# A change to a kernel

A Trainium2 kernel in Tile for eight cores. Each change is traced through the code before it is run; then its result is given, and at the end why.

## The inputs

The reference program's inputs, by name, type and shape, before any split over the cores:

~~~text
x: bfloat16 [4, 384, 64, 64]
L0_conv_ln_w: bfloat16 [384]
L0_conv_ln_b: bfloat16 [384]
L0_conv_in_proj_w: bfloat16 [1536, 384]
L0_conv_conv_w: bfloat16 [768, 1, 4]
L0_conv_conv_b: bfloat16 [768]
L0_conv_x_proj_w: bfloat16 [56, 768]
L0_conv_dt_w: bfloat16 [768, 24]
L0_conv_dt_b: bfloat16 [768]
L0_conv_A_log: bfloat16 [768, 16]
L0_conv_D: bfloat16 [768]
L0_conv_out_proj_w: bfloat16 [384, 768]
L1_conv_w_qkv: bfloat16 [1152, 384]
L1_conv_b_qkv: bfloat16 [1152]
L1_conv_w_proj: bfloat16 [384, 384]
L1_conv_b_proj: bfloat16 [384]
L1_conv_rel_bias: bfloat16 [12, 7, 7]
~~~

## The kernel

This version passes the check below. Parts that the changes do not touch are left out, as marked.

~~~python
from concourse import mybir
import concourse.bass as bass
from concourse.kernels.custom_comms.operand import DstId, remote_transfer
from concourse.libnrt import (
    TRN2_NUM_CORES_PER_NODE as NODE,
    PhysicalAddress,
    get_dma_mask_from_physical,
    logical_to_physical_core_id,
)
from concourse.masks import make_identity
BF = mybir.dt.bfloat16
F32 = mybir.dt.float32
ALU = mybir.AluOpType
AF = mybir.ActivationFunctionType
AX = mybir.AxisListType
T = 512
NCH = 8
# ... lines 18 to 38 left out
def kernel(tc, ins, outs):
    nc = tc.nc
    out = outs[0]
    V, S, G, PE = nc.vector, nc.scalar, nc.gpsimd, nc.tensor
    pid = nc.partition_id()
    half = pid % 2
    RG = [list(range(8))]
# ... lines 46 to 48 left out
    def gather(buf, cuts):
        dst = buf[:, 1:8]
        with tc.collective(replica_groups=RG, shared_outs=[dst], sems=len(cuts) + 1) as c:
            passed = c.remote_sem_update_broadcast(c.sems[len(cuts)]).ins
            for arm in tc.SwitchCoreId([mybir.EngineType.Pool], n=arms):
# ... lines 54 to 67 left out
    def swap(dst, src):
        with tc.collective(replica_groups=RG, shared_outs=[dst], sems=2) as c:
            passed = c.remote_sem_update_broadcast(c.sems[1]).ins
            n = 0
            for arm in tc.SwitchCoreId([mybir.EngineType.Pool], n=arms):
# ... lines 73 to 84 left out
    cc_dram = [nc.dram_tensor(f"cc_dram{k}", [16, T], BF) for k in range(NCH)]
    dg_dram = [[nc.dram_tensor(f"dg_dram{k}_{q}", [128, 4, 4, 128], BF) for q in range(4)] for k in range(2)]
    bias_dram = [nc.dram_tensor(f"bias_dram{q}", [64, 12 * ks], BF) for q, ks in enumerate((14 * 14, 10 * 22))]
    v_dram = nc.dram_tensor("v_dram", [2660, 12 * 33], BF)
    with tc.sbuf_pool(name="const", bufs=1) as cp, tc.sbuf_pool(name="big", bufs=1) as bigp:
        ident = cp.tile([128, 128], BF, name="ident")
        make_identity(nc, ident[:])
# ... lines 92 to 95 left out
        R = bigp.tile([128, 3, 70, 64], BF, name="R")
        xp = bigp.tile([128, 3, 38, 70], BF, name="xp")
        XE = 27
        bm = [bigp.tile([128, 12, ks], BF, name=f"bm{q}") for q, ks in enumerate((196, 220))]
        def x_rows(r0, r1):
            for c in range(3):
                V.tensor_copy(xp[:, c, r0:r1, 3:67], R[:, c, bass.ds(half * 32 + r0, r1 - r0), :])
            for c in range(3):
                G.tensor_copy(xp[:, c, r0:r1, 0:3], xp[:, c, r0:r1, 3:4].to_broadcast([128, r1 - r0, 3]))
                G.tensor_copy(xp[:, c, r0:r1, 67:70], xp[:, c, r0:r1, 66:67].to_broadcast([128, r1 - r0, 3]))
        Gs = cp.tile([128, 3, 384], BF, name="Gs")
        wqT = cp.tile([128, 3, 1152], BF, name="wqT")
# ... lines 108 to 121 left out
        so2 = cp.tile([128, 3, 2], F32, name="so2")
        xsum = cp.tile([128, 3, NCH], F32, name="xsum")
        xsq = cp.tile([128, 3, NCH], F32, name="xsq")
# ... lines 125 to 135 left out
        def finish_stats(sp, pp, mean_e2, so):
            hl = sp.tile([128, 3, 2, 2], BF, name="hl")
            V.tensor_scalar(out=hl[:, :, 0, :], in0=mean_e2[:], scalar1=1.0 / 12.0, scalar2=None, op0=ALU.mult)
            V.scalar_tensor_tensor(out=hl[:, :, 1, :], in0=mean_e2[:], scalar=1.0 / 12.0, in1=hl[:, :, 0, :], op0=ALU.mult,
                                   op1=ALU.subtract)
            ps = pp.tile([128, 3, 2, 2], F32, tag="misc", name="gst")
            for m in range(3):
                for k in range(3):
                    PE.matmul(ps[:, m], lhsT=Gs[:, k, m * 128 : (m + 1) * 128], rhs=hl[:, k],
                              start=(k == 0), stop=(k == 2))
            g = sp.tile([128, 3, 2], F32, name="gstat")
            V.tensor_reduce(out=g[:], in_=ps[:].rearrange("p m s q -> p m q s"), axis=AX.X, op=ALU.add)
            v = sp.tile([128, 3], F32, name="gvar")
            V.scalar_tensor_tensor(out=v[:], in0=g[:, :, 0], scalar=-1.0, in1=g[:, :, 0], op0=ALU.mult, op1=ALU.mult)
            V.scalar_tensor_tensor(out=v[:], in0=g[:, :, 1], scalar=EPS, in1=v[:], op0=ALU.add, op1=ALU.add)
            G.tensor_tensor(out=so[:, :, 0], in0=v[:], in1=mhalf[:, 0:3], op=ALU.pow)
            V.scalar_tensor_tensor(out=so[:, :, 1], in0=g[:, :, 0], scalar=-1.0, in1=so[:, :, 0], op0=ALU.mult, op1=ALU.mult)
        with tc.sbuf_pool(name="prep", bufs=1) as wp, tc.psum_pool(name="prepps", bufs=2) as pp:
            wrow = wp.tile([128, 2, 3, 384], BF, name="wrow")
            wsrc = ins["L0_conv_in_proj_w"].rearrange("(j hh t p) c -> hh p j t c", j=2, hh=2, p=128)
            def load_x(ct, hf):
                nc.sync.dma_start(
                    out=R[:, ct, 3 + 32 * hf : 35 + 32 * hf, :],
# ... lines 159 to 191 left out
            def bn(ct, st, q):
                V.bn_stats(out=st[:, q, :], in_=R[:, ct, 3 + q * 8 : 11 + q * 8, :].rearrange("p a b -> p (a b)"))
            def aggr(st, n, dst):
                mv = wp.tile([128, 2], F32, tag="mv", bufs=2, name="mv")
                V.bn_aggr(out=mv[:], in_=st[:, 0:n])
                V.scalar_tensor_tensor(out=dst[:, 1:2], in0=mv[:, 0:1], scalar=mv[:, 0:1], in1=mv[:, 1:2],
                                       op0=ALU.mult, op1=ALU.add)
                V.tensor_copy(dst[:, 0:1], mv[:, 0:1])
            def act_squares(ct, r0, r1, slot):
                jk = wp.tile([128, 2048], BF, tag="jk", bufs=2, name="jk")
                S.activation(out=jk[:, 0 : (r1 - r0) * 64], in_=R[:, ct, 3 + r0 : 3 + r1, :], func=AF.Square,
                             accum_out=acc[:, 1, slot : slot + 1])
            def row_sums(ps, ct, q0, q1, lo, hi):
                for q in range(q0, q1):
                    PE.matmul(ps[:], lhsT=ident[:], rhs=R[:, ct, 3 + q * 8 : 11 + q * 8, :].rearrange("p a b -> p (a b)"),
                              start=(q == lo), stop=(q == hi - 1))
            def reduce_sums(ps, slot):
                jk = wp.tile([128, 2048], BF, tag="jk", bufs=2, name="jk")
                S.activation(out=jk[:, 0:512], in_=ps[:], func=AF.Identity, accum_out=acc[:, 0, slot : slot + 1])
            with tc.manual_schedule(engines={mybir.EngineType.DVE, mybir.EngineType.Activation, mybir.EngineType.Pool, mybir.EngineType.PE}):
                warm0 = wp.tile([128, 1], F32, name="warm0")
                S.activation(out=warm0[:], in_=mhalf[:, 0:1], func=AF.Exp)
# ... lines 214 to 223 left out
                for b in range(4):
                    G.tensor_copy(sel[:, b, :], ident[0:4, b : b + 1].to_broadcast([4, 128]))
# ... lines 226 to 244 left out
                def transposed(hf, copy):
                    for k in range(3):
                        ps = pp.tile([128, 768], BF, tag="tr", name="psT")
                        for i in range(3):
                            PE.transpose(ps[:, i * 128 : (i + 1) * 128], wrow[:, hf, i, k * 128 : (k + 1) * 128], ident[:])
                        copy(out=WTr[:, k, hf * 384 : (hf + 1) * 384], in_=ps[:, 0:384])
                        V.tensor_scalar(out=WT[:, k, hf * 384 : (hf + 1) * 384], in0=WTr[:, k, hf * 384 : (hf + 1) * 384],
                                        scalar1=lnwf[:, k : k + 1], scalar2=None, op0=ALU.mult)
# ... lines 253 to 260 left out
                S.activation(out=cmx[:], in_=pscm[:, 0:384], func=AF.Copy, scale=-1.0 / 384.0)
                for k in range(3):
                    G.tensor_tensor(out=WT[:, k, 0:384], in0=cmx[:], in1=WT[:, k, 0:384], op=ALU.add)
# ... lines 264 to 270 left out
                V.tensor_scalar(out=me2a[:], in0=me2a[:], scalar1=0.625, scalar2=None, op0=ALU.mult)
                V.tensor_tensor(out=acc[:, 1, 0:1], in0=acc[:, 1, 0:1], in1=acc[:, 1, 1:2], op=ALU.add)
                V.tensor_scalar(out=me1[:, 1, :], in0=acc[:, :, 0], scalar1=1.0 / 4096.0, scalar2=None, op0=ALU.mult)
                V.scalar_tensor_tensor(out=me1[:, 2, :], in0=acc[:, :, 2], scalar=1.0 / 4096.0, in1=me2a[:],
                                       op0=ALU.mult, op1=ALU.add)
                finish_stats(wp, pp, me1, so1)
# ... lines 277 to 280 left out
                S.activation(out=An[:], in_=al[:], func=AF.Exp)
                pscm = transposed(1, S.copy)
                V.tensor_scalar(out=cmz, in0=pscm[:, 0:384], scalar1=-1.0 / 384.0, scalar2=None, op0=ALU.mult)
# ... lines 284 to 289 left out
                V.tensor_scalar(out=An[:], in0=An[:], scalar1=-1.0, scalar2=None, op0=ALU.mult)
                ps = pp.tile([128, 768], BF, tag="tr", name="psT2")
                for dt in range(3):
                    PE.transpose(ps[:, dt * 64 : dt * 64 + 56], xprow[:, dt * 128 : (dt + 1) * 128], ident[0:56, 0:56])
# ... lines 294 to 298 left out
                for dt in range(3):
                    PE.transpose(ps[0:24, dt * 128 : (dt + 1) * 128], dtrow[:, dt, :], ident[:])
# ... lines 301 to 304 left out
        NJ = NCH * 48
        with (
# ... lines 307 to 310 left out
            tc.psum_pool(name="psb", bufs=2, reuse_waits="tile") as psbp,
            tc.psum_pool(name="psm", bufs=2, reuse_waits="tile") as psm,
        ):
            st = [dict() for _ in range(NCH)]
            dAs = []
            for m in range(NB):
                t = p1.tile([128, 2, T], BF, name=f"dA{m}")
                G.memset(t[:, :, 0:1], 0.0)
                dAs.append(t)
            sq_v = xpm[:, 5184 : 5184 + 3 * T].rearrange("p (c t) -> p c t", c=3)
            xdx_v = xpm[0:80, 6720 : 6720 + T]
            jk = xpm[:, 7232 : 7232 + T]
            def rows(k):
                return R[:, :, 3 + 8 * k : 11 + 8 * k, :].rearrange("p c a b -> p c (a b)")
            fill = []
            def mps(name, shape=None, dtype=F32):
                shape = shape or [128, T]
                if fill:
                    fill[0] += 1
                    if fill[0] % 2:
                        return psbp.tile(shape, dtype, tag="b", name=name)
                return psm.tile(shape, dtype, tag="m", name=name)
            def f_sq(k, ct):
                if ct == 0:
                    st[k]["sq"] = sq_v
                S.activation(out=st[k]["sq"][:, ct, :], in_=rows(k)[:, ct, :], func=AF.Square, scale=so1[:, ct, 0:1],
                             bias=so1[:, ct, 1:2])
            def f_stat(k):
# ... lines 339 to 341 left out
                for b in range(4):
                    tb = slice(b * 128, (b + 1) * 128)
                    for ct in range(3):
                        PE.matmul(ps[:, b, 0:2], lhsT=rows(k)[:, ct, tb], rhs=shl[:, ct, :], start=(ct == 0), stop=False)
                        PE.matmul(ps[:, b, 0:2], lhsT=ones[:], rhs=ohl[:, ct, :], start=False, stop=(ct == 2))
                    for ct in range(3):
                        PE.matmul(ps[:, b, 2:3], lhsT=d["sq"][:, ct, tb], rhs=ones[:, 0:1], start=(ct == 0), stop=(ct == 2))
            def f_var(k, q):
                d = st[k]
                if q == 0:
                    m = d["lnm"] = p2.tile([128, 4, 3], F32, tag="lnm", name="lnm")
                    V.tensor_scalar(out=m[:], in0=d["ps_stat"][:], scalar1=1.0 / 384.0, scalar2=None, op0=ALU.mult)
                    return
                m = d["lnm"]
                if q == 1:
                    V.tensor_tensor(out=m[:, :, 0], in0=m[:, :, 0], in1=m[:, :, 1], op=ALU.add)
                elif q == 2:
                    v = d["lnv"] = p2.tile([128, 4], F32, tag="lnv", name="lnv")
                    V.scalar_tensor_tensor(out=v[:], in0=m[:, :, 0], scalar=-1.0, in1=m[:, :, 0], op0=ALU.mult, op1=ALU.mult)
                else:
                    v = d["lnv"]
                    V.scalar_tensor_tensor(out=v[:], in0=m[:, :, 2], scalar=EPS, in1=v[:], op0=ALU.add, op1=ALU.add)
# ... lines 364 to 368 left out
            def f_rT(k):
                d = st[k]
                ps = mps("ps_rT", [4, 128], BF)
                PE.transpose(ps[:], d["lnr"][:], ident[:])
                d["ps_rT"] = ps
            def f_rTe(k, copy=None):
                d = st[k]
                r = p2.tile([4, 128], BF, tag="rT", name="rT")
                (copy or S.copy)(out=r[:], in_=d["ps_rT"][:])
# ... lines 378 to 384 left out
            def f_rb(k, copy=None):
                d = st[k]
                rb = p2.tile([128, T], BF, tag="rb", name="rb")
                (copy or S.copy)(out=rb[:], in_=d["ps_rb"][:])
# ... lines 389 to 395 left out
            def f_xr(k):
                d = st[k]
                xr = p2.tile([128, 3, T], BF, tag="xr", name="xr")
                V.tensor_tensor(out=xr[:], in0=rows(k), in1=d["rb"][:].unsqueeze(1).to_broadcast([128, 3, T]), op=ALU.mult)
                d["xr"] = xr
                xb = p2.tile([128, 3, T + 3], BF, tag="xb", name="xb")
# ... lines 402 to 404 left out
                else:
                    G.tensor_copy(xb[:, :, 0:3], st[k - 1]["xb"][:, :, T : T + 3])
# ... lines 407 to 413 left out
            def f_xbv(k, i):
                V.tensor_scalar(out=st[k]["xb"][:, i, 3 : T + 3], in0=st[k].pop(("in", i))[:], scalar1=wbias[:, i : i + 1],
                                scalar2=None, op0=ALU.add)
            def f_zv(k, i):
                d = st[k]
                if i == 0:
                    d["zs"] = p3.tile([128, 3, T], BF, tag="zs", bufs=3, name="zs")
                V.tensor_scalar(out=d["zs"][:, i, :], in0=d.pop(("in", 3 + i))[:], scalar1=wbias[:, 3 + i : 4 + i],
                                scalar2=None, op0=ALU.add)
            def f_zr(k, i):
                d = st[k]
                if i == 0:
                    d["zs"] = p3.tile([128, 3, T], BF, tag="zs", bufs=3, name="zs")
                S.activation(out=d["zs"][:, i, :], in_=d.pop(("in", 3 + i))[:], func=AF.Identity, bias=wbias[:, 3 + i : 4 + i])
            def f_zsv(k):
                zs = st[k]["zs"]
                S.activation(out=zs[:], in_=zs[:], func=AF.Silu)
            def f_xb(k, i):
                S.activation(out=st[k]["xb"][:, i, 3 : T + 3], in_=st[k].pop(("in", i))[:], func=AF.Identity,
                             bias=wbias[:, i : i + 1])
            def yps(m, name):
                return psy.tile([128, T], F32, tag=f"y{m % 2}", name=name)
            cv_turn = {(k + 2, 0): 3 * k for k in range(NCH)}
            cv_turn[1, 2] = 1
            def f_conv(k, i, m0=0, m1=4):
# ... lines 439 to 441 left out
                for kk in range(m0, m1):
                    PE.matmul(ps[:], lhsT=cwd[:, i, kk, :], rhs=st[k]["xb"][:, i, kk : kk + T], start=(kk == 0), stop=(kk == 3))
            def f_xc(k, i):
                d = st[k]
                if i == 0:
                    d["xc"] = p3.tile([128, 3, T], BF, tag="xc", bufs=3, name="xc")
                S.activation(out=d["xc"][:, i, :], in_=d.pop(("cv", i))[:], func=AF.Silu, bias=cb[:, i : i + 1])
# ... lines 449 to 453 left out
            def f_xd(k, copy=None):
                d = st[k]
                xd = p2.tile([80, T], BF, tag="xd", name="xd")
                d["xd"] = xd
                (copy or S.copy)(out=xd[:], in_=d["ps_xd"][0:80, :])
            def f_xsp(k):
                ps = mps("ps_xs")
                st[k]["ps_xs"] = ps
                for q, t in enumerate((st[k]["xd"], st[k]["xdx"])):
                    PE.matmul(ps[0:80, :], lhsT=ident[0:80, 0:80], rhs=t[:], start=(q == 0), stop=(q == 1))
            def f_xse(k):
                xs = p2.tile([80, T], BF, tag="xs", name="xs")
                st[k]["xs"] = xs
                S.copy(out=xs[:], in_=st[k]["ps_xs"][0:80, :])
# ... lines 468 to 470 left out
            def f_xs(k):
                xs = p2.tile([80, T], BF, tag="xs", name="xs")
                st[k]["xs"] = xs
                V.tensor_tensor(out=xs[:], in0=st[k]["xd"][:],
                                in1=st[k]["xdx"], op=ALU.add)
# ... lines 476 to 505 left out
            def f_loadC(k, q):
                Cb = p3.tile([128, 4, T], BF, tag="Cb", bufs=4, name="Cb")
                st[k]["Cb", q] = Cb
                nc.sync.dma_start(out=Cb[:], in_=cc_dram[k][4 * q : 4 * q + 4, :].unsqueeze(0).to_broadcast([128, 4, T]))
            def f_bTp():
                ps = mps("ps_bT", [128, 4, 80], BF)
                for b in range(4):
                    PE.transpose(ps[:, b, :], st[0]["xs"][:, b * 128 : (b + 1) * 128], ident[0:80, 0:80])
                st[0]["bT"] = ps
            def f_bT():
                bT = p1.tile([128, 2, 4], BF, name="bT")
                V.tensor_copy(bT[:], st[0].pop("bT")[:, :, 32:34].rearrange("p b n -> p n b"))
                V.tensor_tensor(out=st[0]["Dg", 0][:, 0:2], in0=ident[:].unsqueeze(1).unsqueeze(1).to_broadcast([128, 2, 4, 128]),
                                in1=bT[:].unsqueeze(3).to_broadcast([128, 2, 4, 128]), op=ALU.mult)
# ... lines 520 to 523 left out
            def f_sp(k, i):
                d = st[k]
                if i == 0:
                    d["dt"] = p2.tile([128, 3, T], BF, tag="dt", name="dtt")
                S.activation(out=d["dt"][:, i, :], in_=d.pop(("dtp", i))[:], func=AF.Softplus, bias=dtb[:, i : i + 1])
                d["sp"] = i + 1
            def f_u(k, i=None):
# ... lines 531 to 534 left out
                V.tensor_tensor(out=d["u"][:, c], in0=d["dt"][:, c], in1=d["xc"][:, c], op=ALU.mult)
            def f_utp(k, i):
# ... lines 537 to 541 left out
                for b in range(4):
                    PE.transpose(ps[:, b, :], d["u"][:, i, b * 128 : (b + 1) * 128], ident[:])
            def f_ut(k, i, copy=None):
                d = st[k]
                (copy or S.copy)(out=d["uT"][:, i], in_=d.pop(("utp", i))[:])
            def f_a0p(k):
                d = st[k]
                t = p1.tile([128, 3, NS], F32, tag="a0p", name="a0p")
                G.tensor_tensor(out=t[:], in0=An[:], in1=d["dt"][:, :, 0:1].to_broadcast([128, 3, NS]), op=ALU.mult)
                d["a0p"] = t
            def f_a0(k):
                d = st[k]
                t = p2.tile([128, 3, NS], F32, tag="a0", name="a0")
                S.activation(out=t[:], in_=d["a0p"][:], func=AF.Exp)
                d["a0"] = t
            def f_ah(k, i):
                d = st[k]
                t = p3.tile([128, NS], BF, tag="ah", name="ah")
                G.tensor_tensor(out=t[:], in0=d["a0"][:, i, :], in1=carry[:, i, :], op=ALU.mult)
                d["ah", i] = t
            def f_yz(k, i):
                d = st[k]
                d["yz"] = d["ys"]
                V.tensor_tensor(out=d["yz"][:, i, :], in0=d["y"][i][:], in1=d["zs"][:, i, :], op=ALU.mult)
            def f_yzs(k, i):
                d = st[k]
                V.tensor_tensor(out=d["ys"][:, i, :], in0=d["ys"][:, i, :], in1=d["zs"][:, i, :], op=ALU.mult)
            def f_ye(k, i):
                d = st[k]
                if i == 0:
                    d["ys"] = p1.tile([128, 3, T], BF, tag="ys", name="ys")
                S.copy(out=d["ys"][:, i, :], in_=d["y"][i][:])
            def f_yz3(k):
                d = st[k]
                d["yz"] = d["ys"]
                V.tensor_tensor(out=d["yz"][:], in0=d["ys"][:], in1=d["zs"][:], op=ALU.mult)
# ... lines 578 to 583 left out
            def f_own(k, c):
                d = st[k]
                if c == 0:
                    d["own"] = p1.tile([128, 3, T], BF, tag="own", name="own")
                S.copy(out=d["own"][:, c, :], in_=d.pop(("op", c))[:])
            def f_pox(k):
                pt = p1.tile([128, 3, T], BF, tag="pt", name="pt")
                st[k]["pt"] = pt
                swap(pt[:], st[k]["own"][:])
            def f_resp(k, c):
                d = st[k]
                ps = mps("ps_r")
                d["rp", c] = ps
                PE.matmul(ps[:], lhsT=ident[:], rhs=d["own"][:, c, :], start=True, stop=False)
                PE.matmul(ps[:], lhsT=ident[:], rhs=rows(k)[:, c, :], start=False, stop=False)
                PE.matmul(ps[:], lhsT=ident[:], rhs=d["pt"][:, c, :], start=False, stop=True)
# ... lines 600 to 610 stand in the diff
            def where(j):
                return j // 48, j % 48 // 16, j % 16
            def e_exp(j):
                k, i, n = where(j)
                S.activation(out=dAs[j // 2 % NB][:, j % 2, 1:T], in_=st[k]["dt"][:, i, 1:T], func=AF.Exp, scale=An[:, i, n : n + 1])
            def e_b(j):
                k, i, n = where(j)
                d = st[k]
                if j % 2 == 0:
                    bps[j // 2] = psbp.tile([128, 2, T], F32, tag="b", name="b_ps")
                t = bps[j // 2][:, j % 2, :]
                thin = not any(f.__name__ in PE_SIDE for f, _ in ev.get(j - 2, ()))
                for b in ((1, 2) if thin else ()) + (1, 2, 3, 0):
                    PE.matmul(t[:, b * 128 : (b + 1) * 128], lhsT=d["uT"][:, i, b, :], rhs=d["Dg", n // 4][:, n % 4, b, :],
                              start=True, stop=(b > 0 or k == 0))
                if k > 0:
                    PE.matmul(t[:, 0:1], lhsT=ident[:], rhs=d["ah", i][:, n : n + 1], start=False, stop=True)
            def e_scan(j):
                k, i, n = where(j)
                if n % 4 == 0:
                    hs[k, i, n // 4] = p3.tile([128, 4, T], BF, tag="h", bufs=5, name="h")
                V.tensor_tensor_scan(out=hs[k, i, n // 4][:, n % 4 : n % 4 + 2, :].rearrange("p a t -> p (a t)"),
                                     data0=dAs[j // 2 % NB][:].rearrange("p a t -> p (a t)"),
                                     data1=bps.pop(j // 2)[:].rearrange("p a t -> p (a t)"), initial=0.0,
                                     op0=ALU.mult, op1=ALU.add)
            def e_hc(j, m, eng):
# ... lines 637 to 639 left out
                if k < NCH - 1:
                    G.tensor_copy(carry[:, i, n + 1 - m : n + 1], h[:, sl, T - 1])
                eng.tensor_tensor(out=h[:, sl, :], in0=h[:, sl, :], in1=st[k]["Cb", n // 4][:, sl, :], op=ALU.mult)
# ... lines 643 to 646 left out
            def e_y(k, i, n):
                PE.matmul(st[k]["y"][i][:], lhsT=ident[:], rhs=hs[k, i, n // 4][:, n % 4, :], start=False, stop=(n == NS - 1))
# ... lines 649 to 653 left out
            def unit(f, p, i, a, m):
                at(a, f, p, i, 0, m)
                at(a + 1, f, p, i, m, 4)
# ... lines 657 to 663 left out
            def place_pre1(b0, p):
# ... lines 665 to 669 left out
                for i in range(3):
                    unit(f_inp, p, i, b0 + 16 + 2 * i, 2)
                    at(b0 + 18 + 2 * i, f_xb, p, i)
                    unit(f_inp, p, 3 + i, b0 + 22 + 2 * i, 2)
                    at(b0 + 24 + 2 * i, f_zr, p, i)
                at(b0 + 31, f_zsv, p)
                for i in range(3):
                    unit(f_conv, p, i, b0 + (29, 31, 32)[i], (2, 3, 2)[i])
# ... lines 678 to 691 left out
            for k in range(NCH):
                b0 = 48 * k
                for i in range(3):
                    at(b0 + 16 * i + (10 if (k, i) == (0, 2) else 6), f_dx, k, i)
                    if (k, i) != (NCH - 1, 2):
                        at(y_slot(k, i, NS - 1) + 1, f_ye, k, i)
                    if k == NCH - 1 and i < 2:
                        at(y_slot(k, i, NS - 1) + 2, f_yzs, k, i)
                if k > 0:
                    p = k - 1
                    for i in range(3):
                        at(b0 + 10 + 2 * i, f_op, p, i)
                        at(b0 + 11 + 2 * i, f_own, p, i)
                        r0 = b0 + (50 if p < NCH - 2 else 40) + 3 * i
                        at(r0, f_resp, p, i)
                        at(r0 + 1, f_res, p, i)
                    at(b0 + 9, f_yz3, p)
                    at(b0 + 20, f_pox, p)
                    if k + 1 < NCH:
                        at(b0 + 7, f_xs, k + 1)
                        at(b0 + 8, f_bc, k + 1)
                        if k + 2 < NCH:
                            place_pre1(b0, k + 2)
                        place_pre2(b0, k + 1, b0 + 39, 2)
                    if k + 2 < NCH:
                        place_front(b0 + (2 if k == 1 else 0), k + 2)
            place_front(9, 2)
            for i in range(3):
                unit(f_conv, 1, i, 5 + 2 * i, 2)
# ... lines 721 to 726 left out
            for i in range(3):
                unit(f_inp, 0, 3 + i, 13 + 2 * i, 2)
                at(15 + 2 * i, f_zv, 0, i)
                unit(f_inp, 1, 3 + i, 19 + 2 * i, 2)
# ... lines 731 to 735 left out
            def f_edge():
                for c in range(3):
                    G.tensor_copy(R[:, c, 0:3, :], R[:, c, 3:4, :].to_broadcast([128, 3, 64]))
# ... lines 739 to 747 left out
            for k in range(1, NCH):
# ... lines 749 to 754 left out
            def f_wl(nm, src, pool, tag):
                t = pool.tile([128, 3 if tag == "xr" else 4, T], BF, tag=tag, bufs={"h": 5, "xr": 2}[tag], name="stg")
                nc.sync.dma_start(out=t[:, 0:3, 0:384], in_=src.rearrange("(t p) c -> p t c", p=128))
                stg[nm] = t
            def f_wt(nm, k):
                ps = mps("ps_w", [128, 384], BF)
                stg[nm, k] = ps
                for i in range(3):
                    PE.transpose(ps[:, i * 128 : (i + 1) * 128], stg[nm][:, i, k * 128 : (k + 1) * 128], ident[:])
            def f_wc(nm, k, copy=None):
                (copy or S.copy)(out=wdst[nm](k), in_=stg.pop((nm, k))[:])
            wqkv = ins["L1_conv_w_qkv"]
            wdst = {
                "op": lambda k: opT[:, k, :],
                "q": lambda k: wqT[:, k, 0:384],
                "k": lambda k: wqT[:, k, 384:768],
                "v": lambda k: wqT[:, k, 768:1152],
# ... lines 772 to 776 left out
            w0 = 48 * (NCH - 1)
# ... lines 778 to 802 left out
            def preload(func):
                S.activation(out=warm[:], in_=mhalf[:, 0:1], func=func)
            ACT_NS = {"f_sq": 707, "f_xb": 571, "f_xc": 571, "f_zr": 571, "f_zsv": 1560, "f_sp": 571, "f_own": 478, "f_ye": 478,
                      "f_xd": 478, "f_ut": 478, "f_res": 1150, "f_rb": 478, "f_rTe": 160, "f_a0": 133, "f_wc": 371}
# ... lines 807 to 815 left out
            bursts = [(11, 13), (36, 44)] + [(48 * k + 28, 48 * k + 35) for k in range(1, NCH - 1)]
# ... lines 817 to 826 left out
            with tc.manual_schedule():
                def dummy(n):
                    ps = psbp.tile([128, T], F32, tag="b", name="warm_ps")
                    for _ in range(n):
                        PE.matmul(ps[:], lhsT=ident[:], rhs=rows(0)[:, 0, :], start=True, stop=True)
# ... lines 832 to 842 left out
                for ct in range(3):
                    V.tensor_scalar(out=WT[:, ct, 0:384], in0=WT[:, ct, 0:384], scalar1=so1[:, ct, 0:1], scalar2=None,
                                    op0=ALU.mult)
# ... lines 846 to 856 left out
                for k in range(3):
                    G.tensor_tensor(out=WT[:, k, 384:768], in0=cmz, in1=WT[:, k, 384:768], op=ALU.add)
                for dt in range(3):
                    for k in range(4):
                        V.tensor_scalar(out=cwd[:, dt, k, :], in0=ident[:], scalar1=cwf[:, dt, k : k + 1], scalar2=None,
                                        op0=ALU.mult)
# ... lines 863 to 865 left out
                for dt in range(3):
                    V.tensor_scalar(out=Dd[:, dt, :], in0=ident[:], scalar1=Dvf[:, dt : dt + 1], scalar2=None, op0=ALU.mult)
# ... lines 868 to 878 left out
                for ct in range(3):
                    V.tensor_scalar(out=WT[:, ct, 384:768], in0=WT[:, ct, 384:768], scalar1=so1[:, ct, 0:1], scalar2=None,
                                    op0=ALU.mult)
# ... lines 882 to 919 left out
                for k in range(NCH):
# ... lines 921 to 939 left out
                    for args in summed.get(s, ()):
                        e_y(*args)
                    for f, args in ev.get(s, ()):
                        f(*args)
                        act_take(f.__name__)
                        clock["dve"] += DVE_NS.get(f.__name__, 0)
                    if s < NJ:
                        exps(s + int(lead.get(s, 3)))
                        if s >= 0 and lead[s] > 0:
                            exps(s + LA, clock["dve"] - 800)
                p = NCH - 1
                f_yz(p, 2)
                for i in range(3):
                    f_op(p, i)
# ... lines 954 to 962 stand in the diff
            tc.sbuf_pool(name="a3", bufs=3) as a3,
            tc.psum_pool(name="pS", bufs=4) as pS,
            tc.psum_pool(name="pT", bufs=1) as pT,
            tc.psum_pool(name="pO", bufs=1) as pO,
            tc.psum_pool(name="pM", bufs=2) as pM,
        ):
            vts = []
            for i in range(3):
                t = a1.tile([128, 12, 33], BF, name=f"vt{i}")
                G.memset(t[:, :, 32:33], 1.0)
                vts.append(t)
# ... lines 974 to 991 stand in the diff
            def q_bias():
                psq = pM.tile([128, 512], F32, tag="m", name="psq")
                for i in (0, 1, 2, 6, 7, 8):
                    for k in range(3):
                        PE.matmul(psq[:, i : i + 1], lhsT=wqT[:, k, i * 128 : (i + 1) * 128], rhs=o2b[:, k : k + 1],
                                  start=(k == 0), stop=(k == 2))
                V.tensor_tensor(out=bq[:], in0=psq[:, 0:3], in1=bqkv[:, 0:3], op=ALU.add)
                V.tensor_scalar(out=bq[:], in0=bq[:], scalar1=SC, scalar2=None, op0=ALU.mult)
                bvb = a1.tile([128, 3], BF, name="bvb")
                V.tensor_tensor(out=bvb[:], in0=psq[:, 6:9], in1=bqkv[:, 6:9], op=ALU.add)
                return bvb
            def p_bias(bvb):
                psp = pM.tile([128, 512], F32, tag="m", name="psp")
                for i in range(3):
# ... lines 1006 to 1008 left out
                V.tensor_tensor(out=bp[:], in0=psp[:, 0:3], in1=bproj[:], op=ALU.add)
            K = a1.tile([128, 3, 38, 70], BF, name="K")
# ... lines 1011 to 1024 left out
            def bank(spare, name):
                return pS.tile([128, 512], F32, tag="S", name=name) if spare else pM.tile([128, 512], F32, tag="m", name=name)
            def v_blk(i, spare=False):
                m = min(128, 2660 - i * 128)
                ps = bank(spare, "psV")
                for k in range(3):
                    PE.matmul(ps[0:m, 0:384], lhsT=xpf[:, k, i * 128 : i * 128 + m], rhs=wqs[:, k, 768:1152],
                              start=(k == 0), stop=(k == 2))
                yield
                t = vts[i % 3]
                S.copy(out=t[0:m, :, 0:32], in_=ps[0:m, 0:384].rearrange("p (h c) -> p h c", c=32))
                nc.sync.dma_start(out=v_dram[i * 128 : i * 128 + m, :], in_=t[0:m].rearrange("p h c -> p (h c)"))
            def q_blk(bi, i, spare=False):
                r0, QR, QC = bands[bi]
                nt = 32 // QC
                if i == 0:
                    ctx["Q", bi] = a2.tile([128, 3, nt, 2, 64], BF, tag="Q", name="Q")
                ps = bank(spare, "psQ")
                for k in range(3):
                    PE.matmul(ps[:, 0 : QR * 64], lhsT=wqs[:, k, i * 128 : (i + 1) * 128],
                              rhs=xp[:, k, 3 + r0 : 3 + r0 + QR, 3:67], start=(k == 0), stop=(k == 2))
                yield
                pv = ps[:, 0 : QR * 64].rearrange("p (a c s b) -> p a c s b", c=nt, s=2, b=QC)
                for ab in range(2):
                    o = ctx["Q", bi][:, i, :, ab, :].rearrange("p c (a b) -> p a c b", b=QC)
                    V.tensor_scalar(out=o, in0=pv[:, :, :, ab, :], scalar1=SC, scalar2=bq[:, i : i + 1], op0=ALU.mult,
                                    op1=ALU.add)
            def k_blk(i, k0, nk, spare=False):
                ps = bank(spare, "psK")
                for k in range(3):
                    PE.matmul(ps[:, 0 : nk * 70], lhsT=wqs[:, k, 384 + i * 128 : 384 + (i + 1) * 128],
# ... lines 1056 to 1062 stand in the diff
            def v_win(bi, t):
                r0, QR, QC = bands[bi]
                KR, KC = (QR + 6) // 2, QC + 6
                Vw = a3.tile([128, 2, 2, 12, 33], BF, tag="Vw", name="Vw")
                ctx["Vw", bi, t] = Vw
                for ab in range(2):
                    for j in range(2):
                        off = ((r0 + KR * j) * 70 + t * 2 * QC + QC * ab) * VE
                        src = bass.AP(tensor=vflat.tensor, offset=vflat.offset + off,
                                      ap=[[70 * VE, KR], [VE, KC], [1, VE]])
                        nc.sync.dma_start(out=Vw[0 : KR * KC, ab, j].rearrange("p h c -> p (h c)"), in_=src)
            def stage_s(u):
                bi, t, g = groups[u]
                r0, QR, QC = bands[bi]
                KR, KC = QR + 6, QC + 6
                Qt = ctx["Q", bi]
                out = []
                for hh in range(4):
                    pb = 32 * hh
                    ps = pS.tile([128, KR * KC], F32, tag="S", name="psS")
                    for ab in range(2):
                        c0 = t * 2 * QC + QC * ab
                        PE.matmul(ps[64 * ab : 64 * ab + 64, :], lhsT=Qt[pb : pb + 32, g, t, ab, :],
                                  rhs=K[pb : pb + 32, g, r0 : r0 + KR, c0 : c0 + KC], start=True, stop=True)
                    out.append(ps)
                ctx["S", u] = out
            def stage_e(u):
                bi, t, g = groups[u]
                r0, QR, QC = bands[bi]
                ks = (QR + 6) * (QC + 6)
                bmt = bm[0 if QR == 8 else 1]
                P = a3.tile([128, 4, ks], BF, tag="P", name="P")
                sn = a2.tile([128, 4, ks], F32, tag="sn", name="sn")
                nm = a3.tile([128, 4], F32, tag="nm", name="nm")
                ctx["P", u] = P
                for hh, ps in enumerate(ctx.pop(("S", u))):
                    V.tensor_tensor_reduce(out=sn[:, hh, :], in0=ps[:], in1=bmt[:, g * 4 + hh, :], scale=-1.0,
                                           scalar=3.0e38, op0=ALU.add, op1=ALU.min, accum_out=nm[:, hh : hh + 1])
                    S.activation(out=P[:, hh, :], in_=sn[:, hh, :], func=AF.Exp, scale=-1.0, bias=nm[:, hh : hh + 1])
            def stage_t(u):
# ... lines 1103 to 1105 left out
                P = ctx.pop(("P", u))
                pt_ps = pT.tile([128, 4, 2, 128], BF, tag="pt", name="pt_ps")
                for hh in range(4):
                    for j in range(2):
                        for _ in range(2 if hh < 2 and not units.get(u + 1) else 1):
                            PE.transpose(pt_ps[0:kh, hh, j, :], P[:, hh, j * kh : (j + 1) * kh], ident[:])
                ctx["pt", u] = pt_ps
            def stage_c(u):
# ... lines 1114 to 1118 left out
                V.tensor_copy(PTt[0:kh], ctx.pop(("pt", u))[0:kh])
            def stage_v(u):
# ... lines 1121 to 1123 left out
                PTt = ctx.pop(("PT", u))
# ... lines 1125 to 1134 left out
            def norm(bi, t):
                O = ctx.pop("O")
# ... lines 1137 to 1139 left out
                V.tensor_tensor(out=On[:].rearrange("p (h c) -> p h c", c=32), in0=O[:, :, 0:32],
                                in1=ri[:].unsqueeze(2).to_broadcast([128, 12, 32]), op=ALU.mult)
                ctx["On", bi, t] = On
            def o_tr(bi, t):
                On = ctx.pop(("On", bi, t))
                po_ps = pM.tile([128, 3, 128], BF, tag="m", name="po_ps")
                for k in range(3):
                    PE.transpose(po_ps[:, k, :], On[:, k * 128 : (k + 1) * 128], ident[:])
# ... lines 1148 to 1150 left out
                S.copy(out=ctx["OT", bi][:, :, t, :], in_=po_ps[:])
            Rf = R[:].rearrange("p c a b -> p (c a b)")
            def proj(bi, c):
# ... lines 1154 to 1163 left out
                ps = pM.tile([128, 512], F32, tag="m", name="psF")
# ... lines 1165 to 1169 left out
                if last:
                    PE.matmul(ps[:, 0:N], lhsT=ident[:], rhs=xr, start=False, stop=True)
                yield
                fin = ctx["ev", bi][:, 0, c, :]
                S.activation(out=fin, in_=ps[:, 0:N], func=AF.Identity, bias=bp[:, c : c + 1])
                if not last:
                    fin = fin.rearrange("p (a b) -> p a b", b=64)
                    G.tensor_tensor(out=fin, in0=fin, in1=xr, op=ALU.add)
                if c == 2:
                    send(bi)
            Rf = R[:].rearrange("p c a b -> p (c a b)")
# ... lines 1181 to 1184 left out
            def store(bi):
                r0, QR, QC = bands[bi]
                ev = ctx.pop(("ev", bi))
                for arm in tc.SwitchCoreId([mybir.EngineType.SP], n=arms):
                    if arm.logical % 8 == 0:
                        for sl in cuts(bi):
                            for b in range(4):
                                for h in range(2) if sl.stop - sl.start > 1 else (slice(0, 2),):
                                    rows = out[b, 128 * sl.start : 128 * sl.stop].rearrange("(t p) (h a) b -> p h t a b", p=128, h=2)
                                    if isinstance(h, slice):
                                        nc.sync.dma_start(
                                            out=rows[:, :, 0, r0 : r0 + QR, :].rearrange("p h a b -> p h (a b)"),
                                            in_=ev[:, 2 * b : 2 * b + 2, sl.start],
                                        )
                                    else:
                                        nc.sync.dma_start(
                                            out=rows[:, h, :, r0 : r0 + QR, :].rearrange("p t a b -> p t (a b)"),
# ... lines 1202 to 1206 left out
            def v_range(bi):
                k0, nk = new_rows(bi)
                return range(0 if bi == 0 else (k0 * 70 + 127) // 128, min(21, ((k0 + nk) * 70 + 127) // 128))
            NU = len(groups)
            early, units = {}, {}
            pend = []
            def flush(n):
                while len(pend) > n:
                    for _ in pend.pop(0):
                        pass
            def unit(gen, room=1):
                flush(room)
                next(gen)
                pend.append(gen)
# ... lines 1221 to 1238 left out
            for bi in range(1, len(bands)):
                u0, u1 = first[bi - 1], first[bi]
                k0, nk = new_rows(bi)
                queue += [(0, u1 - 5, 1152, v_blk, (i,)) for i in v_range(bi)]
                queue += [(0, u1 - 2, 840, k_blk, (i, r, 4)) for i in range(3) for r in range(k0, k0 + nk, 4)]
                queue += [(u0, u1 - 2, 192 * bands[bi][1], q_blk, (bi, i)) for i in range(3)]
            end = first[len(bands) - 1] - 1
            mean = (sum(n[2] for n in queue) + sum(load.get(u, 0) for u in range(end))) / end
            for u in range(end):
                while queue:
                    ready = [n for n in queue if n[0] <= u]
                    due = [n for n in queue if n[1] <= u]
                    behind = sum(load.get(v, 0) for v in range(u + 1)) - mean * (u + 1)
                    if due:
                        n = due[0]
                    elif ready and behind + ready[0][2] / 2 <= 0 and load.get(u, 0) < 1.5 * mean:
                        n = ready[0]
                    else:
                        break
# ... lines 1258 to 1283 stand in the diff
                        stage_c(u - 1)
                    if 0 <= u - 2 < NU:
                        stage_v(u - 2)
# ... lines 1287 to 1293 stand in the diff
class _Tagged:
    def __init__(self, pool, tag):
        self.pool, self.tag = pool, tag
    def tile(self, shape, dtype, tag=None, name=None):
        return self.pool.tile(shape, dtype, tag=self.tag, name=name)
~~~

## The check

Each version is built for the chip and then run in the instruction-level simulator with its race detector on. The run must end, and the outputs must be finite and agree with the reference within bounds. A version can fail by a data race, a semaphore race, a deadlock, NaN or inf, wrong values, a read of memory that it has not written, or a refusal by the build. The simulator fills memory that was never written with NaN and refuses most reads of bytes that still belong to an earlier tile. Tile gives a tile its slot at its first write; tiles of one tag take their slots in the order in which the code first writes them, while other ready work may be reordered; a deadlock over slots is found when the kernel is built. The race detector takes semaphore waits and drains, with what follows from them, as order. Queue order serves between TensorE's matmuls and transposes, except in the row-tile case below; on another engine it does not order a compute instruction's write after an earlier compute instruction's read, whatever the distance. It also counts as data races, when nothing orders them, two engines on one PSUM bank and 32-partition quadrant, reads included; two matmuls from different row tiles of one tiling mode into one bank and quadrant; and two Pool instructions in which different Q7 cores both read or both write the same 16 partitions, the cores being counted from each operand's start partition. A wait on an engine's compute instruction covers its earlier compute instructions. Most reads of SBUF or PSUM bytes last written under another tensor's name are refused, padding included.

## Change 1, to the kernel above

~~~diff
--- before.py
+++ after.py
@@ -600,11 +600,7 @@
             def f_res(k, c):
                 ps = st[k].pop(("rp", c))
                 S.activation(out=rows(k)[:, c, :], in_=ps[:], func=AF.Identity, accum_out=xsum[:, c, k : k + 1])
-                if k < NCH - 1:
-                    S.activation(out=jk, in_=ps[:], func=AF.Square, accum_out=xsq[:, c, k : k + 1])
-                else:
-                    V.tensor_tensor_reduce(out=jk, in0=ps[:], in1=rows(k)[:, c, :], scale=1.0, scalar=0.0, op0=ALU.mult,
-                                           op1=ALU.add, accum_out=xsq[:, c, k : k + 1])
+                S.activation(out=jk, in_=ps[:], func=AF.Square, accum_out=xsq[:, c, k : k + 1])
             bps, hs = {}, {}
             PE_SIDE = {"f_in1", "f_inp", "f_conv", "f_op", "f_resp", "f_dtp", "f_xdp", "f_rbp", "f_dx", "f_stat"}
             ev = {}
@@ -954,9 +950,23 @@
                     f_own(p, i)
                 f_pox(p)
                 x_rows(0, XE)
+                d = st[p]
+                tb = [psbp.tile([128, 2, T], F32, tag="b", name="ps_r") for _ in range(2)]
+                rp = [tb[0][:, 0, :], tb[0][:, 1, :], tb[1][:, 0, :]]
                 for c in range(3):
-                    f_resp(p, c)
-                    f_res(p, c)
+                    PE.matmul(rp[c], lhsT=ident[:], rhs=d["own"][:, c, :], start=True, stop=False)
+                    PE.matmul(rp[c], lhsT=ident[:], rhs=rows(p)[:, c, :], start=False, stop=False)
+                ps = psm.tile([128, T], F32, tag="m", name="warm_ps")
+                for _ in range(3):
+                    PE.matmul(ps[:], lhsT=ident[:], rhs=rows(0)[:, 0, :], start=True, stop=True)
+                for c in range(3):
+                    PE.matmul(rp[c], lhsT=ident[:], rhs=d["pt"][:, c, :], start=False, stop=True)
+                    S.activation(out=rows(p)[:, c, :], in_=rp[c], func=AF.Identity, accum_out=xsum[:, c, p : p + 1])
+                    V.tensor_tensor_reduce(out=jk, in0=rp[c], in1=rows(p)[:, c, :], scale=1.0, scalar=0.0, op0=ALU.mult,
+                                           op1=ALU.add, accum_out=xsq[:, c, p : p + 1])
+                ps = psm.tile([128, T], F32, tag="m", name="warm_ps")
+                for _ in range(4):
+                    PE.matmul(ps[:], lhsT=ident[:], rhs=rows(0)[:, 0, :], start=True, stop=True)
         with (
             tc.sbuf_pool(name="a1", bufs=1) as a1,
             tc.sbuf_pool(name="a2", bufs=2) as a2,
@@ -974,18 +984,22 @@
             for c in range(3):
                 G.tensor_copy(R[:, c, 67:70, :], R[:, c, 66:67, :].to_broadcast([128, 3, 64]))
             me2 = a1.tile([128, 3, 2], F32, name="me2")
-            V.tensor_reduce(out=me2[:, :, 0], in_=xsum[:], axis=AX.X, op=ALU.add)
-            V.tensor_reduce(out=me2[:, :, 1], in_=xsq[:], axis=AX.X, op=ALU.add)
-            V.tensor_scalar(out=me2[:], in0=me2[:], scalar1=1.0 / 4096.0, scalar2=None, op0=ALU.mult)
-            finish_stats(a1, _Tagged(pM, "m"), me2, so2)
-            x_rows(XE, 38)
             wqs = a1.tile([128, 3, 1152], BF, name="wqs")
-            for o, n in ((768, 384), (0, 768)):
-                for k in range(3):
-                    V.tensor_scalar(out=wqs[:, k, o : o + n], in0=wqT[:, k, o : o + n], scalar1=so2[:, k, 0:1], scalar2=None,
-                                    op0=ALU.mult)
             o2b = a1.tile([128, 3], BF, name="o2b")
-            V.tensor_copy(o2b[:], so2[:, :, 1])
+            with tc.manual_schedule(engines={mybir.EngineType.PE, mybir.EngineType.DVE, mybir.EngineType.Activation}):
+                V.tensor_reduce(out=me2[:, :, 0], in_=xsum[:], axis=AX.X, op=ALU.add)
+                V.tensor_reduce(out=me2[:, :, 1], in_=xsq[:], axis=AX.X, op=ALU.add)
+                V.tensor_scalar(out=me2[:], in0=me2[:], scalar1=1.0 / 4096.0, scalar2=None, op0=ALU.mult)
+                finish_stats(a1, _Tagged(pM, "m"), me2, so2)
+                ps = pM.tile([128, 512], F32, tag="m", name="warm_ps")
+                for _ in range(6):
+                    PE.matmul(ps[:], lhsT=ident[:], rhs=R[:, 0, 3:11, :], start=True, stop=True)
+                V.tensor_copy(o2b[:], so2[:, :, 1])
+                for o, n in ((0, 768), (768, 384)):
+                    for k in range(3):
+                        V.tensor_scalar(out=wqs[:, k, o : o + n], in0=wqT[:, k, o : o + n], scalar1=so2[:, k, 0:1],
+                                        scalar2=None, op0=ALU.mult)
+                x_rows(XE, 38)
             SC = 32.0 ** -0.5
             bq = a1.tile([128, 3], F32, name="bq")
             bp = a1.tile([128, 3], F32, name="bp")
@@ -1056,7 +1070,7 @@
                               rhs=xp[:, k, k0 : k0 + nk, :], start=(k == 0), stop=(k == 2))
                 yield
                 o, src = K[:, i, k0 : k0 + nk, :], ps[:, 0 : nk * 70].rearrange("p (a b) -> p a b", b=70)
-                if spare:
+                if spare and i == 0:
                     V.tensor_copy(o, src)
                 else:
                     S.copy(out=o, in_=src)
@@ -1258,26 +1272,34 @@
                     queue.remove(n)
                     place(u, n[3], *n[4], w=n[2])
             with tc.manual_schedule(engines={mybir.EngineType.PE, mybir.EngineType.DVE, mybir.EngineType.Activation}):
-                for i in v_range(0):
-                    unit(v_blk(i, True), 3)
-                unit(k_blk(0, 0, 7, True), 3)
-                unit(k_blk(0, 7, 7, True), 3)
                 bvb = q_bias()
-                unit(q_blk(0, 0, True), 3)
-                for i in (1, 2):
-                    unit(k_blk(i, 0, 7, True), 3)
-                    unit(k_blk(i, 7, 7, True), 3)
-                    unit(q_blk(0, i, True), 3)
+                vs = list(v_range(0))
+                def kq(i):
+                    unit(k_blk(i, 0, 7, i < 2))
+                    unit(k_blk(i, 7, 7, i < 2))
+                    unit(q_blk(0, i, i < 2))
+                def vv(n):
+                    for _ in range(n):
+                        unit(v_blk(vs.pop(0)))
+                kq(0)
+                vv(3)
+                stage_s(0)
+                stage_e(0)
+                vv(2)
+                kq(1)
+                vv(3)
+                stage_s(1)
+                vv(len(vs))
+                kq(2)
                 flush(0)
                 v_win(0, 0)
-                stage_s(0)
                 for u in range(max(max(early), max(units)) + 2):
                     flush(0)
                     if u == 1:
                         p_bias(bvb)
                     for f, args in early.get(u, ()):
                         f(*args)
-                    if u < NU:
+                    if 0 < u < NU:
                         stage_e(u)
                     if 0 <= u - 1 < NU:
                         stage_t(u - 1)
@@ -1287,7 +1309,7 @@
                     here = units.get(u, ())
                     for f, args in here[:1]:
                         unit(f(*args))
-                    if u + 1 < NU:
+                    if 0 < u < NU - 1:
                         stage_s(u + 1)
                     for f, args in here[1:]:
                         unit(f(*args))
~~~

### Trace

1. Hunks in order.
 - `f_res`: the branch for the last chunk goes; Square on ScalarE always fills `xsq`.
 - Tail of chunk 7: `f_resp`/`f_res` become inline code on two `psbp` tiles of tag "b" (`rp[0..2]`), plus two `psm` "m" `warm_ps` tiles.
 - Statistics: moved into a `manual_schedule` for PE, DVE and Activation; one more pM "m" `warm_ps`; the `wqs` column order is swapped; `x_rows(XE, 38)` comes after `wqs`.
 - `k_blk`: VectorE evacuates only when `spare and i == 0`.
 - Attention prologue: `q_bias` first, `kq`/`vv` interleaved with `stage_s(0)`, `stage_e(0)`, `stage_s(1)`; pending room falls from 3 to 1.
 - Loop: `stage_e` for `0 < u < NU`, `stage_s(u + 1)` for `0 < u < NU - 1`.

2. Does any chunk lose its sums? The loop over k places `f_res` for p = k-1 = 0..6, each writing `xsum[:, c, p]` and `xsq[:, c, p]`. Chunk 7 is written by the inline code with `p = NCH - 1`. All eight columns exist before `V.tensor_reduce(... in_=xsq[:])`.

3. Banks of `rp`. A `[128, 2, T]` F32 tile has 4096 bytes per partition, two banks. `rp[0]` and `rp[1]` are the two banks of `tb[0]`; `rp[2]` is the first of `tb[1]`. Three groups stay open while later ones start, and the Trainium skill's PSUM page says a start clears bits over the whole bank it targets. Each start has its own bank, so no partial sum is lost. The `warm_ps` matmuls go to `psm`, a different pool. The final `start=False, stop=True` therefore adds as intended. `tb[1][:, 1, :]` is neither written nor read.

4. Slots there. Two "b" tiles with `bufs=2`: the earlier "b" tiles are the `bps` ones, consumed by `e_scan`, and possibly `mps` ones. The last `bps` tiles are read by `e_scan` before this, so both slots come free without anything later on PE. `psm` gets two further tiles with two slots, each needing only earlier evacuations. No cycle.

5. Orders on `rows(p)`. PE reads `rows(p)[:, c, :]` in the second matmul; ScalarE overwrites it after reading `rp[c]`, which needs the later `pt` matmul of that c. A wait on that matmul covers the earlier PE reads. VectorE then reads `rows(p)[:, c, :]` and `rp[c]`, so it follows ScalarE's write: the two engines are not on that bank together. While VectorE reads `rp[0]`, PE may write `rp[1]`, another bank. `tensor_tensor_reduce` has one PSUM and one SBUF input, within the one-PSUM-input rule.

6. Does `x_rows(0, XE)` meet this? It reads R rows up to 32 + 27 = 59 exclusive; `rows(7)` is 59..66. Disjoint. `jk` is `xpm[:, 7232:7744]`. If xpm is a flat view of xp (its definition is left out), xp channel 2 rows 0..26 end at 5320 + 1890 = 7210, below 7232. `x_rows(XE, 38)` rewrites those bytes later; the VectorE writes are tracked accesses to the same tile, and the move only makes them later.

7. Warm matmuls: `rhs=rows(0)[:, 0, :]` has 512 columns; `R[:, 0, 3:11, :]` is 8 x 64 = 512 into `ps[:]` of 512 columns, the form `q_blk` also uses. R rows 3..10 hold data since load and `f_res`. Their outputs are never read, so nothing depends on the values.

8. Statistics block. The pM "m" tiles are `gst`, `warm_ps`, then `psq` in `q_bias`, with two slots. `psq` takes the slot of `gst` after its `tensor_reduce`. VectorE order: the reduces, the `finish_stats` operations, a wait for the Pool `pow` into `so[:, :, 0]`, then `so2[:, :, 1]`, `o2b`, six `wqs` pieces, `x_rows`. Pool's `pow` needs only `v` and `mhalf`, both produced earlier on VectorE. The pieces 0..767 and 768..1151 cover all 1152 columns. The Pool edge copies in `x_rows` follow VectorE's copies by dependency; every Pool operand there starts at partition 0.

9. Are K and Q evacuated in issue order before `stage_s(0)`? `unit` calls `flush(1)`, then `next`, so at most two are pending. `kq(0)` leaves k(7) and q0 pending. `vv(3)`: the first v flushes k(7), the second flushes q0, the third flushes v0; v1 and v2 remain. So the `K[:, 0, 0:14]` and `Q[:, 0]` writes have been traced before `stage_s(0)` reads rows 0..13 (QR = 8, KR = 14). The group list is left out; one `norm` per (bi, t) over 12 heads, with `g * 4 + hh`, points to g innermost, hence g = 0 then 1.

10. Next trip. `vv(2)` flushes v1, v2 and leaves v3, v4. `kq(1)` leaves k(7) and q1; `vv(3)` flushes both, leaving v6, v7. `stage_s(1)` has its K and Q. If `new_rows(0)` is (0, 14), as the two seven-row calls suggest, the range is (980 + 127)//128 = 8 blocks: 3 + 2 + 3 = 8, and `vv(len(vs))` is `vv(0)`. `kq(2)` uses pM; `flush(0)` finishes all before `v_win(0, 0)` and before `stage_s(2)` at u = 1.

11. Deadlock over "S" (four slots)? The sequence is 3 for `kq(0)`, 4 for `stage_s(0)`, 3 for `kq(1)`, 4 for `stage_s(1)`. `stage_s(0)` needs slots from the k, k, q tiles, evacuated by earlier VectorE instructions. `kq(1)` needs slots read by the `stage_e(0)` reductions, which depend on `stage_s(0)`, earlier on PE. `stage_s(1)` needs all four: the last `stage_s(0)` tile is read in `stage_e(0)`, and k, k, q of `kq(1)` are flushed. `stage_s(2)` comes at u = 1 after `stage_e(1)` in the same trip. Each wait points backward.

12. "m" in the prologue: psq is read inside `q_bias`; the v tiles never exceed one pending plus the new one, matching two slots. ScalarE has `stage_e(0)` activations ahead of the copies of v1 and v2; v3 on PE waits for the copy of v1, and the activations wait for VectorE behind `stage_s(0)`, which precedes v3. No loop.

13. Row tiles: `stage_s` matmuls of different `pb` go to different S tiles, so different banks; slot reuse passes through a read by VectorE and its wait.

14. Loop coverage: `stage_e(0)` and both first `stage_s` calls precede it; u = 1..NU-2 issues `stage_s(2..NU-1)`; `stage_e(1..NU-1)` follows. `stage_t(0)` at u = 1 pops `ctx["P", 0]`. `sn` (2), P and nm (3) hold no more tiles live than their buffers: one extra unit is not created, only moved earlier.

15. Weighing: no fault found. The riskiest new access is `stage_s(0)` reading K and Q with units still pending; `flush(room)` in `unit`, run by `vv(3)`, closes it. Unseen lines (groups, bands, lines 1011 to 1024) leave small doubt. The forecast is that the version will pass.

Verdict before the run: it passes the check (chance of passing: 87 in 100).

### Result

The version passed the check.

## Why change 1 passed

A near version deadlocked:

~~~text
concourse.bass_interp.DeadlockException: Deadlock detected!
Tile psK_14796 (needed by I-14797, InstMatmult from kernel.py::1069) is waiting for a slot of tag 'S' of pool 'pS' (bufs=4); all of that tag's slots are held by psS_14782, psS_14785, psS_14788, psS_14791.
Tile Vw_15131 (needed by I-15132, InstDMACopy from kernel.py::1087) is waiting for a slot of tag 'Vw' (without tag= or offset=, a tile's tag is its name) of pool 'a3' (bufs=3); all of that tag's slots are held by Vw_14814, Vw_14819, Vw_14944.
If the tiles on a line above must be live at the same time, raise bufs= for their tag or give some of them another tag.
[cut]
~~~

From that version to this one:

~~~diff
--- before.py
+++ after.py
@@ -1276,7 +1276,7 @@
                 vs = list(v_range(0))
                 def kq(i):
-                    unit(k_blk(i, 0, 7, True))
-                    unit(k_blk(i, 7, 7, True))
-                    unit(q_blk(0, i, True))
+                    unit(k_blk(i, 0, 7, i < 2))
+                    unit(k_blk(i, 7, 7, i < 2))
+                    unit(q_blk(0, i, i < 2))
                 def vv(n):
                     for _ in range(n):
~~~

The narrow place is tag "S" of pool `pS`, `bufs=4`. Each `stage_s` writes four `psS` tiles, so one call fills every slot, and those slots come back only when that unit's `stage_e` reads them.

After `stage_s(1)` the prologue calls `kq(2)`, while `stage_e(1)` stands later, in the loop under `if 0 < u < NU:`. `bank(spare, ...)` takes an S tile when `spare` is true. In the near version all three `kq` calls passed `True`, so a `psK` tile of `kq(2)` asked for a fifth S slot. Its message shows this: `psK_14796` waits for tag 'S', all four slots held by four `psS` tiles. The message names no unit, but the lines that differ change only `kq(2)`, and before it the S tiles still unread are those of `stage_s(1)`, whose reader is issued later on VectorE. The `Vw` line is likely a consequence.

Here `unit(k_blk(i, 0, 7, i < 2))` and its two companions give `False` for `i == 2`. Those tiles go to `pM` tag "m", whose two slots are turned over by `flush(room)`. `kq(1)` may still use S, because `stage_e(0)` was issued before it and frees the slots of `stage_s(0)`. The rule comes from Tile's slot order and the message.

On a chip. No chip run of this version is shown, and a pass in the simulator leaves that open.

The trace in hindsight. The forecast was right. Step 11 decided it: it counts S tiles call by call and finds `stage_e(0)` ahead of `kq(1)`; step 10 notes that `kq(2)` uses pM. Neither says that this choice is what avoids the deadlock, and step 15 ranks the pending K and Q reads as riskiest instead.

Step 13 is false in one detail, "slot reuse passes through a read by VectorE": `stage_s(1)` also reuses the slots of the two `psK` tiles of `kq(1)`, which ScalarE reads, because `if spare and i == 0:` fails for `i == 1`. The wait on that read orders the reuse just as well, so the step's conclusion stands.

Steps 6 and 9 and 10 rested on left-out lines (the definition of `xpm`, `groups`, `new_rows`); the pass settles that nothing failed there. It also settles the `pM` and `psbp` slot doubts for the build.

To carry over. When, under `manual_schedule`, blocks that borrow a pool's slots are moved after a stage that fills all of that tag's slots, check that the stage's reader is issued before the next borrower, that the borrower takes another tag or pool, or that the tag has enough `bufs`.
